# A change to a kernel

A Trainium2 kernel in raw Bass. Each change is traced through the code before it is run; then its result is given, and at the end why.

## The inputs

From the reference program:

~~~python
kernel_name = 'mk_adj_preln_d2_adj_512_576a16'
~~~

The reference program's inputs, by name, type and shape:

~~~text
x: float32 [4096, 512]
adj: float32 [4096, 4096]
L0_gnn_Wq: float32 [512, 512]
L0_gnn_bq: float32 [512]
L0_gnn_Wk: float32 [512, 512]
L0_gnn_bk: float32 [512]
L0_gnn_Wv: float32 [512, 512]
L0_gnn_bv: float32 [512]
L1_gnn_weight: float32 [512, 512]
L1_gnn_linear_i: float32 [1, 8, 64]
L1_gnn_linear_j: float32 [1, 8, 64]
~~~

## The kernel

This version passes the check below. Parts that the changes do not touch are left out, as marked.

~~~python
from contextlib import ExitStack
import concourse.bass as bass
from concourse import mybir
N, D, P = 4096, 512, 128
H, F = 8, 64
C = D // P
NT = N // P
BW = 512
NB = N // BW
Q = 4
NG = NT // Q
LAG = 2
SLOTS = 4
EPS = 1e-5
ALPHA = 0.2
BIG = 1e10
HALF = 0.5 / float(D) ** 0.5
G_UP = 1024.0
W_UP = 256.0
V_UP = 16.0
P_UP = 32768.0
class Count:
    def __init__(self, sem):
        self.sem, self.base, self.n = sem, 0, 0
    def inc(self, instruction, by=1):
        instruction.then_inc(self.sem, by)
        self.n += by
    def now(self):
        return self.base + self.n if self.n else self.base
    def enter(self, k, per):
        self.start, self.per = self.n, per
        self.base, self.n = k * per + self.start, 0
    def leave(self, times):
        assert self.n == self.per, (self.n, self.per)
        self.base, self.n = 0, self.start + times * self.per
class Tile:
    def __init__(self, k, off):
        self.t, self.par, self.n = 2 * k + off, off % 2, k + off // 2
def build(nc, x, adj, wq, bq, wk, bk, wv, bv, w1, lin_i, lin_j, out):
    f32, f16 = mybir.dt.float32, mybir.dt.float16
    i32, u32 = mybir.dt.int32, mybir.dt.uint32
    ALU, ACT, AX = mybir.AluOpType, mybir.ActivationFunctionType, mybir.AxisListType
    RMAX = bass.bass_isa.ReduceOp.max
    ds = bass.ds
    tt_dram = nc.dram_tensor("tt_scratch", (NT, P, 2 * C * P), f16, kind="Internal").ap()
    aijt_dram = nc.dram_tensor("aijt_scratch", (2 * H, N), f32, kind="Internal").ap()
    x1_dram = nc.dram_tensor("x1_scratch", (N, D), f32, kind="Internal").ap()
    wh_dram = nc.dram_tensor("wh_scratch", (N, D), f32, kind="Internal").ap()
    with ExitStack() as ctx:
        def sb(name, shape, dt):
            return ctx.enter_context(nc.sbuf_tensor(name, shape, dt))
        def sem(name):
            return ctx.enter_context(nc.semaphore(name))
# ... lines 54 to 58 left out
        gmat = sb("gmat", [P, 2, C, D], f16)
        w1p = sb("w1p", [P, 2, C, D], f16)
        wij = sb("wij", [P, 2, C, 2 * H], f16)
        xt = sb("xt", [P, 2, D], f32)
# ... lines 63 to 98 left out
        vraw = v[:, :, :, :].rearrange("p a b c -> p (a b c)").bitcast(f32)
        wraw = vraw[:, 0:4 * C * D].rearrange("p (m c n) -> p m c n", m=4, c=C)
        wt = vraw[:, 4 * C * D:6 * C * D].rearrange("p (m c n) -> p m c n", m=2, c=C)
        bkb = vraw[:, 6 * C * D:6 * C * D + C * P].rearrange("p (c n) -> p c n", c=C)
        linb = xt[:, :, :]
        w1lin = [vraw[:, 7 * C * D:8 * C * D].rearrange("p (c n) -> p c n", c=C), wraw[:, 1]]
        wvp = work[:, :].rearrange("p (a c n) -> p a c n", a=2, c=C)
        pt = work[:, :].rearrange("p (s a n) -> p s a n", s=SLOTS, a=2)
        split = gmat[:, :, :, :].rearrange("p a c n -> p (a c n)").rearrange("p (s a n) -> p s a n", s=SLOTS, a=2)
# ... lines 108 to 119 left out
        bank = [ctx.enter_context(nc.psum_tensor(f"bank{i}", [P, BW], f32)) for i in range(8)]
# ... lines 121 to 135 left out
        b_rows_in, bkcol_in, lin_in, bv_in = sem("b_rows_in"), sem("bkcol_in"), sem("lin_in"), sem("bv_in")
        w1lin_ok, wij_ok = sem("w1lin_ok"), sem("wij_ok")
        ident_ok, consts_ok, ident_0, u_ok = sem("ident_ok"), sem("consts_ok"), sem("ident_0"), sem("u_ok")
        wt_mm, wt_act, wt_dve, bkb_ok = sem("wt_mm"), sem("wt_act"), sem("wt_dve"), sem("bkb_ok")
        g_mm, fold_mm, g_hi, g_lo, fold_ok = sem("g_mm"), sem("fold_mm"), sem("g_hi"), sem("g_lo"), sem("fold_ok")
        r_ok = sem("r_ok")
        wv_hi, wv_lo, w1_hi, w1_lo = sem("wv_hi"), sem("wv_lo"), sem("w1_hi"), sem("w1_lo")
        xg_in = [sem("xg0_in"), sem("xg1_in")]
        x_stats, rstd_ok, h_ok, xg_used = sem("x_stats"), sem("rstd_ok"), sem("h_ok"), sem("xg_used")
        h_hi, h_lo = sem("h_hi"), sem("h_lo")
        ht_in = [sem(f"ht{q}_in") for q in range(Q)]
# ... lines 147 to 160 left out
        red_ok, redall_ok, flag_ok = sem("red_ok"), sem("redall_ok"), sem("flag_ok")
        x1all_in = [sem(f"x1all{g}_in") for g in range(NG)]
        gath_in = [sem(f"gath{g}_in") for g in range(NG)]
        sum_ok, out_out = sem("sum_ok"), sem("out_out")
        ajt_mm, ajt_ok, ajt_out = sem("ajt_mm"), sem("ajt_ok"), sem("ajt_out")
# ... lines 166 to 171 left out
        def general(eng):
            eng.wait_ge(flag_ok, 1)
            return eng.value_load(flag[0:1, 0:1], min_val=0, max_val=1) > 0
        LOOPS = NT // 2 - 1
        def main_phase(eng, step, counts=(), per=()):
# ... lines 177 to 179 left out
            step(Tile(0, 3), Tile(0, 2), Tile(0, 1))
            with eng.Fori(1, LOOPS) as k:
                for c, n in zip(counts, per):
                    c.enter(k - 1, n)
                step(Tile(k, 2), Tile(k, 1), Tile(k, 0))
                step(Tile(k, 3), Tile(k, 2), Tile(k, 1))
            for c, n in zip(counts, per):
                c.leave(LOOPS - 1)
            step(None, Tile(0, NT - 1), Tile(0, NT - 2))
            step(None, None, Tile(0, NT - 1))
        @block.sync
        def _(sp):
            def load_w(m, w):
                sp.dma_start(wraw[:, m], w.rearrange("(c p) n -> p c n", p=P)).then_inc(w_in[m], 16)
            def load_xg(g, par):
                sp.dma_start(xg[:, par], x_groups[g]).then_inc(xg_in[par], 16)
            def load_tb(t):
                sp.dma_start(tb[:, t].rearrange("p a c n -> p (a c n)"), tt_dram[t]).then_inc(tb_in[t], 16)
            def load_row(t):
                for g in range(NB):
                    sp.dma_start(rows[:, t, g * BW:(g + 1) * BW], adj_rows[t][:, g * BW:(g + 1) * BW])\
                        .then_inc(adj_in[t][g], 16)
                sp.dma_start(xt[:, t], x_rows[t]).then_inc(x_in[t], 16)
            load_w(0, wq)
            with nc.allow_non_contiguous_dma(reason="a vector of D floats, a feature to a partition"):
                sp.dma_start(bkcol[:, :], bk.rearrange("(c p) -> p c", p=P)).then_inc(bkcol_in, 16)
            load_w(1, wk)
# ... lines 207 to 215 left out
            def transpose_h(g):
                for q in range(Q):
                    sp.wait_ge(h_lo, Q * g + q + 1)
                    sp.sem_inc(sp_stood, 1)
                    sp.dma_start_transpose(
                        ht[:, :, :, ds((Q * g + q) * P, P)].rearrange("p a c n -> p (a c) n"),
                        hs[:, q].rearrange("p a n -> p (a n)")).then_inc(ht_in[q], 16)
            def reload_xg(g, par):
                sp.wait_ge(xg_used, Q * (g - 1))
                load_xg(g, par)
# ... lines 226 to 229 left out
            def group(g, par, more, load):
                if more:
                    transpose_h(g + 2)
                if load:
                    reload_xg(g + 4, par)
                sp.wait_ge(t_hi, C * g + C)
                sp.wait_ge(t_lo, C * g + C)
                sp.dma_start(tt_dram[ds(g * Q, Q)].rearrange("t p n -> p t n"),
                             tst[:, :, :, :, :].rearrange("p q a c n -> p q (a c n)")).then_inc(t_out, 16)
            for g in range(NG):
                group(g, g % 2, g + 2 < NG, g + 4 < NG)
                if g == 1:
                    sp.wait_ge(t_out, 16)
                    for t in range(2):
                        load_tb(t)
                if g == NG - 3:
                    sp.wait_ge(xg_used, NT)
                    sp.wait_ge(wij_ok, 1)
                    load_row(0)
            sp.wait_ge(t_out, 16 * NG)
            for q in range(Q):
                sp.wait_ge(ht_in[q], 16 * NG)
            load_row(1)
            def transpose(ta, g):
                sp.wait_ge(p_lo, NB * ta.t + g + 1)
                sp.sem_inc(sp_stood, 1)
                if not (isinstance(ta.t, int) and ta.t == 0 and g < SLOTS):
                    sp.wait_ge(av_done, NB * ta.t + g + 1 - SLOTS)
                    sp.sem_inc(sp_stood, 1)
                sp.dma_start_transpose(pt[:, g % SLOTS].rearrange("p a (b n) -> p (a b) n", n=P),
                                       split[:, g % SLOTS].rearrange("p a n -> p (a n)"))\
                    .then_inc(pt_in[g % SLOTS], 16)
            def transpose_h1(tl):
                sp.wait_ge(h1_lo, tl.t + 1)
                sp.sem_inc(sp_stood, 1)
                if not (isinstance(tl.t, int) and tl.t == 0):
                    sp.wait_ge(wh_mm, tl.t)
                    sp.sem_inc(sp_stood, 1)
                sp.dma_start_transpose(h1t[:, :, :, :].rearrange("p a c n -> p (a c) n"),
                                       h1s[:, :, :].rearrange("p a n -> p (a n)")).then_inc(h1t_in, 16)
            def step(tq, ta, tl, last=False):
                more = tq is not None and not last
                for g in range(NB):
                    if ta is not None:
                        transpose(ta, g)
                    if ta is not None and more:
                        sp.dma_start(rows[:, ta.par, g * BW:(g + 1) * BW],
                                     adj_rows[ta.t + 2][:, g * BW:(g + 1) * BW]).then_inc(adj_in[ta.par][g], 16)
                    if tl is not None and g == 1:
                        sp.wait_ge(x1_ok, tl.t + 1)
                        sp.dma_start(x1_rows[tl.t], x1[:, :]).then_inc(x1_out, 16)
                    if tl is not None and g == 3:
                        transpose_h1(tl)
                        if tq is not None:
                            sp.dma_start(xt[:, tl.par], x_rows[tl.t + 2]).then_inc(x_in[tl.par], 16)
                    if tl is not None and g == 6:
                        sp.wait_ge(wh_ok, tl.t + 1)
                        sp.dma_start(wh_rows[tl.t], whs[:, :]).then_inc(wh_out, 16)
                if more:
                    sp.wait_ge(qk_done, NB * (tq.t + 1))
                    sp.dma_start(tb[:, tq.par].rearrange("p a c n -> p (a c n)"), tt_dram[tq.t + 2])\
                        .then_inc(tb_in[tq.par], 16)
# ... lines 292 to 294 left out
            step(Tile(0, 3), Tile(0, 2), Tile(0, 1))
            with sp.Fori(1, LOOPS - 1) as k:
                step(Tile(k, 2), Tile(k, 1), Tile(k, 0))
                step(Tile(k, 3), Tile(k, 2), Tile(k, 1))
            tq, ta, tl = Tile(0, NT - 2), Tile(0, NT - 3), Tile(0, NT - 4)
            for g in range(NB):
                transpose(ta, g)
                sp.dma_start(rows[:, ta.par, g * BW:(g + 1) * BW],
                             adj_rows[ta.t + 2][:, g * BW:(g + 1) * BW]).then_inc(adj_in[ta.par][g], 16)
                if g == 1:
                    sp.wait_ge(x1_ok, tl.t + 1)
                    sp.dma_start(x1_rows[tl.t], x1[:, :]).then_inc(x1_out, 16)
                if g == 3:
                    transpose_h1(tl)
                    sp.dma_start(xt[:, tl.par], x_rows[tl.t + 2]).then_inc(x_in[tl.par], 16)
                if g == 6:
                    sp.wait_ge(wh_ok, tl.t + 1)
                    sp.dma_start(wh_rows[tl.t], whs[:, :]).then_inc(wh_out, 16)
            step(Tile(0, NT - 1), Tile(0, NT - 2), Tile(0, NT - 3), last=True)
            sp.wait_ge(qk_done, NB * NT)
            sp.wait_ge(x1_out, 16 * (NT - 2))
            for g in range(NG - 1):
                sp.dma_start(x1all[:, g * Q:(g + 1) * Q], x1_rows[g * Q:(g + 1) * Q].rearrange("t p n -> p t n"))\
                    .then_inc(x1all_in[g], 16)
            step(None, Tile(0, NT - 1), Tile(0, NT - 2))
            step(None, None, Tile(0, NT - 1))
            sp.wait_ge(x1_out, 16 * NT)
            sp.wait_ge(wh_out, 16 * NT)
            with sp.If(general(sp)):
                for g in range(NG - 1):
                    sp.wait_ge(x1all_in[g], 16)
                for b in range(C):
                    sp.wait_ge(ajt_ok, b + 1)
                    for n in range(NG):
                        t = NG * b + n
                        sp.dma_start(aijt_dram[:, t * P:(t + 1) * P],
                                     aijt[n * 2 * H:(n + 1) * 2 * H, b * P:(b + 1) * P]).then_inc(ajt_out, 16)
                sp.wait_ge(ajt_out, 16 * NT)
                sp.wait_ge(av_done, NB * NT)
                sp.dma_start(gath, wh_rows.rearrange("t p n -> p t n")).then_inc(gen_wh_in, 16)
                sp.wait_ge(p_lo, NB * NT)
                with sp.Fori(0, NT) as t:
                    sp.dma_start(offs, adj_rows[ds(t, 1)].rearrange("t p n -> p (t n)")).then_inc(gen_adj_in, 16)
                    sp.dma_start(x1[:, :], x1_rows[ds(t, 1)].rearrange("t p n -> p (t n)")).then_inc(gen_x1_in, 16)
                    for h in range(H):
                        if h >= 2:
                            sp.wait_ge(gen_sum, H * t + h - 1)
                        sp.dma_start(ajb[h % 2], aijt_dram[H + h:H + h + 1, :].rearrange("a n -> (a n)")
                                     .partition_broadcast(P)).then_inc(gen_aj_in[h % 2], 16)
                    sp.wait_ge(gen_y, H * t + H)
                    sp.dma_start(out_rows[ds(t, 1)].rearrange("t p n -> p (t n)"), y).then_inc(gen_out, 16)
                sp.wait_ge(gen_out, 16 * NT)
            with sp.Else():
                g = NG - 1
                sp.dma_start(x1all[:, g * Q:(g + 1) * Q], x1_rows[g * Q:(g + 1) * Q].rearrange("t p n -> p t n"))\
                    .then_inc(x1all_in[g], 16)
                for g in range(NG):
                    sp.wait_ge(sum_ok, g + 1)
                    sp.dma_start(out_rows[g * Q:(g + 1) * Q].rearrange("t p n -> p t n"),
                                 x1all[:, g * Q:(g + 1) * Q]).then_inc(out_out, 16)
                sp.wait_ge(out_out, 16 * NG)
        @block.gpsimd
        def _(pool):
            step_n = Count(pool_step)
            def settle():
                pool.wait_ge(pool_step, step_n.now())
            pool.memset(ident[:, :], 0.0).then_inc(ident_0, 1)
            pool.memset(mhalf[:, :], -0.5)
            pool.iota(block_base[:, :], pattern=[[BW, NB]], base=0, channel_multiplier=0,
                      allow_small_or_imprecise_dtypes=True).then_inc(consts_ok, 1)
            pool.wait_ge(ident_0, 1)
            pool.affine_select(out=ident[:, :], in_=ident[:, :], compare_op=ALU.not_equal, fill=1.0,
                               base=0, pattern=[[-1, P]], channel_multiplier=1).then_inc(ident_ok, 1)
            pool.wait_ge(consts_ok, 1)
            def rsqrt(n, stats_sem, value, done):
                pool.wait_ge(stats_sem, value)
                pool.sem_inc(pool_stood, 1)
                step_n.inc(nc.gpsimd.tensor_scalar(rstd[:, 0:n], mv[:, 0:n, 1], EPS, None, op0=ALU.add))
                settle()
                nc.gpsimd.tensor_tensor(rstd[:, 0:n], rstd[:, 0:n], mhalf[:, 0:n], ALU.pow).then_inc(done, 1)
            def t_low(g):
                for c in range(C):
                    pool.wait_ge(t_hi, 4 * g + c + 1)
                    nc.gpsimd.tensor_tensor(
                        tst[:, :, 1, c, :], ttmp[c % 2].rearrange("p (q n) -> p q n", q=Q),
                        tst[:, :, 0, c, :], ALU.subtract).then_inc(t_lo, 1)
            rsqrt(Q, x_stats, 1, rstd_ok)
            pool.wait_ge(w_in[3], 16)
            pool.wait_ge(lin_in, 16 * 2)
            nc.gpsimd.tensor_tensor(w1lin[0], wraw[:, 3], linb[:, 0].unsqueeze(1).broadcast_to([P, C, D]),
                                    ALU.mult).then_inc(w1lin_ok, 1)
            rsqrt(Q, x_stats, 2, rstd_ok)
            pool.wait_ge(wt_mm, 2 * C)
            pool.wait_ge(u_ok, 1)
            nc.gpsimd.tensor_tensor(w1lin[1], wraw[:, 3], linb[:, 1].unsqueeze(1).broadcast_to([P, C, D]),
                                    ALU.mult).then_inc(w1lin_ok, 1)
            pool.wait_ge(w1_hi, 1)
            pool.wait_ge(w1lin_ok, 2)
            step_n.inc(nc.gpsimd.tensor_scalar(wraw[:, 3], wraw[:, 3], W_UP, None, op0=ALU.mult))
            settle()
            nc.gpsimd.tensor_tensor(w1p[:, 1], wraw[:, 3], w1p[:, 0], ALU.subtract).then_inc(w1_lo, 1)
            with pool.Fori(0, NG - 2) as g:
                step_n.enter(g, 1)
                rsqrt(Q, x_stats, g + 3, rstd_ok)
                t_low(g)
            step_n.leave(NG - 2)
            t_low(NG - 2)
            t_low(NG - 1)
            def step(tq, ta, tl):
                if ta is None and tl is None:
                    pool.wait_ge(bv_in, 16)
                if ta is not None:
                    pool.wait_ge(x_in[ta.par], 16 * (ta.n + 1))
                    nc.gpsimd.tensor_tensor(xt[:, ta.par], xt[:, ta.par], bvb[:, :], ALU.add).then_inc(xb_ok, 1)
                if tl is not None:
                    rsqrt(1, x1_stats, tl.t + 1, rstd1_ok)
            main_phase(pool, step, (step_n,), (2,))
            pool.wait_ge(red_ok, 1)
            nc.gpsimd.partition_all_reduce(redall[:, :], red[:, :], P, RMAX).then_inc(redall_ok, 1)
            pool.wait_ge(wh_out, 16 * NT)
            with pool.If(general(pool)):
                pool.wait_ge(gen_out, 16 * NT)
            with pool.Else():
                pool.wait_ge(av_done, NB * NT)
                for t in range(NT):
                    pool.indirect_dma_start(out=gath[:, t], out_offset=None, in_=wh_dram[:, :],
                                            in_offset=bass.IndirectOffsetOnAxis(idx_all[:, t:t + 1], 0))\
                        .then_inc(gath_in[t // Q], 16)
        @block.scalar
        def _(act):
            for n in range(C + C // 2):
                act.wait_ge(wt_mm, n + 1)
                nc.scalar.activation(wt[:, n // C, n % C], wt_ps[n % 6][:, :], ACT.Copy).then_inc(wt_act, 1)
            def h_high(g, par, q):
                act.wait_ge(h_ok, Q * g + q + 1)
                if not (isinstance(g, int) and g == 0):
                    act.wait_ge(ht_in[q], 16 * g)
                nc.scalar.activation(hs[:, q, 0], xg[:, par, q], ACT.Relu).then_inc(h_hi, 1)
            def g_high(c):
                act.wait_ge(g_mm, c + 1)
                nc.scalar.activation(gmat[:, 0, c], g_ps[c][:, :], ACT.Copy, scale=HALF * G_UP).then_inc(g_hi, 1)
            def w_high(m, dst, done):
                act.wait_ge(w_in[m], 16)
                nc.scalar.activation(dst[:, 0], wraw[:, m], ACT.Copy, scale=W_UP).then_inc(done, 1)
            def group(g, par, more=True):
                for q in range(Q):
                    act.wait_ge(v_mm, Q * g + q + 1)
                    nc.scalar.activation(v[:, 0, ds(Q * g + q, 1), :].rearrange("p a n -> p (a n)"), v_ps[q][:, :],
                                         ACT.Copy, scale=V_UP / W_UP).then_inc(v_hi, 1)
                    if more and q < 2:
                        h_high(g + 2, par, q)
                for c in range(C):
                    act.wait_ge(t_tmp, C * g + c + 1)
                    if c == 0 and not (isinstance(g, int) and g == 0):
                        act.wait_ge(t_out, 16 * g)
                    nc.scalar.activation(tst[:, :, 0, c, :], ttmp[c % 2].rearrange("p (q n) -> p q n", q=Q),
                                         ACT.Copy).then_inc(t_hi, 1)
                    if more and c < 2:
                        h_high(g + 2, par, c + 2)
            for q in range(Q):
                h_high(0, 0, q)
            w_high(2, wvp, wv_hi)
            for c in range(C - 2):
                g_high(c)
            for q in range(Q):
                h_high(1, 1, q)
            for c in range(C - 2, C):
                g_high(c)
            w_high(3, w1p, w1_hi)
            group(0, 0)
            group(1, 1)
            act.wait_ge(wij_ok, 1)
            with act.Fori(1, NG // 2 - 1) as k:
                group(2 * k, 0)
                group(2 * k + 1, 1)
            group(NG - 2, 0, more=False)
            group(NG - 1, 1, more=False)
            def exps(ta, g):
                nc.scalar.activation(rows[:, ta.par, g * BW:(g + 1) * BW], rows[:, ta.par, g * BW:(g + 1) * BW],
                                     ACT.Exp, scale=2.0, bias=shift[:, ta.par:ta.par + 1],
                                     accum_out=sums[:, ta.par, g:g + 1]).then_inc(exp_done, 1)
            def step(tq, ta, tl):
                if ta is not None:
                    act.wait_ge(shift_ok, ta.t + 1)
                    exps(ta, 0)
                for g in range(NB):
                    if ta is not None:
                        if g + 1 < NB:
                            exps(ta, g + 1)
                        act.wait_ge(exp_done, NB * ta.t + g + 1)
                        if not (isinstance(ta.t, int) and ta.t == 0 and g < SLOTS):
                            act.wait_ge(pt_in[g % SLOTS], 16 * (NB // SLOTS * ta.t + g // SLOTS))
                        nc.scalar.activation(split[:, g % SLOTS, 0], rows[:, ta.par, g * BW:(g + 1) * BW],
                                             ACT.Copy, scale=P_UP)\
                            .then_inc(p_hi, 1)
                    if tl is not None and g == 2:
                        act.wait_ge(h1_ok, tl.t + 1)
                        act.wait_ge(h1t_in, 16 * tl.t)
                        nc.scalar.activation(h1s[:, 0], xt[:, tl.par], ACT.Relu).then_inc(h1_hi, 1)
                    if tl is not None and g == 5:
                        act.wait_ge(wh_mm, tl.t + 1)
                        act.wait_ge(wh_out, 16 * tl.t)
                        nc.scalar.activation(whs[:, :], wh_ps[:, :], ACT.Copy, scale=1.0 / W_UP).then_inc(wh_ok, 1)
            main_phase(act, step)
            with act.If(general(act)):
                def add(t, h):
                    act.wait_ge(gen_aj_in[h % 2], 16 * (H // 2 * t + h // 2 + 1))
                    if h >= 2:
                        act.wait_ge(gen_tr, NB * (H * t + h - 1))
                    nc.scalar.activation(terms[h % 2], ajb[h % 2], ACT.Identity,
                                         bias=aij[:, ds(t, 1), h:h + 1].rearrange("p a b -> p (a b)")).then_inc(gen_sum, 1)
                with act.Fori(0, NT) as t:
                    add(t, 0)
                    for h in range(H):
                        if h + 1 < H:
                            add(t, h + 1)
                        act.wait_ge(gen_shift, H * t + h + 1)
                        nc.scalar.activation(terms[h % 2], terms[h % 2], ACT.Exp, bias=shift[:, h % 2:h % 2 + 1],
                                             accum_out=sums[:, h % 2, 0:1]).then_inc(gen_exp, 1)
                        for g in range(NB):
                            act.wait_ge(gen_tr, NB * (H * t + h) + g + 1)
                            if NB * h + g >= 2:
                                act.wait_ge(gen_av, NB * (H * t + h) + g - 1)
                            nc.scalar.activation(ptf[:, g % 2], bank[g % 4][:, :], ACT.Copy).then_inc(gen_pt, 1)
                    act.wait_ge(gen_av, NB * H * (t + 1))
        @block.vector
        def _(dve):
            chain = Count(dve_step)
            def link(ins):
                chain.inc(ins)
            def settle():
                dve.wait_ge(dve_step, chain.now())
            def alone():
                dve.sem_inc(dve_stood, 1)
            def stats_of(g, par, uses):
                dve.wait_ge(xg_in[par], 16 * uses)
                for q in range(Q):
                    ins = nc.vector.bn_stats(stats[:, q], xg[:, par, q])
                link(ins)
                settle()
                alone()
                for q in range(Q):
                    ins = nc.vector.bn_aggr(mv[:, q], stats[:, q])
                ins.then_inc(x_stats, 1)
            def ln_apply(g, par, q):
                if q == 0:
                    dve.wait_ge(rstd_ok, g + 1)
                nc.vector.tensor_scalar(xg[:, par, q], xg[:, par, q], mv[:, q, 0:1], rstd[:, q:q + 1],
                                        op0=ALU.subtract, op1=ALU.mult).then_inc(h_ok, 1)
            def h_low(g, par, q):
                dve.wait_ge(h_hi, Q * g + q + 1)
                nc.vector.scalar_tensor_tensor(hs[:, q, 1], xg[:, par, q], 0.0, hs[:, q, 0],
                                               ALU.max, ALU.subtract).then_inc(h_lo, 1)
            def r_of(g, par, q):
                if not (isinstance(g, int) and g == 0 and q == 0):
                    dve.wait_ge(xg_used, Q * g + q)
                nc.vector.scalar_tensor_tensor(rtmp, xg[:, par, q], 0.0, w2b[:, :], ALU.max, ALU.mult,
                                               accum_out=r_all[:, ds(Q * g + q, 1)]).then_inc(xg_used, 1)
            def v_low(g, q):
                dve.wait_ge(v_hi, 4 * g + q + 1)
                nc.vector.scalar_tensor_tensor(
                    v[:, 1, ds(4 * g + q, 1), :].rearrange("p a n -> p (a n)"), v_ps[q][:, :], V_UP / W_UP,
                    v[:, 0, ds(4 * g + q, 1), :].rearrange("p a n -> p (a n)"), ALU.mult, ALU.subtract).then_inc(v_lo, 1)
            def t_evict(g, c):
                dve.wait_ge(t_mm, C * g + c + 1)
                if not (isinstance(g, int) and g == 0 and c < 2):
                    dve.wait_ge(t_lo, C * g + c - 1)
                nc.vector.tensor_scalar(ttmp[c % 2], t_ps[c % 2][:, :], 1.0 / G_UP, u_half[:, c:c + 1],
                                        op0=ALU.mult, op1=ALU.add).then_inc(t_tmp, 1)
            def group(g, par, uses=None):
                if uses is not None:
                    stats_of(g + 2, par, uses)
                for q in range(Q):
                    v_low(g, q)
                    if uses is not None and q < 2:
                        ln_apply(g + 2, par, q)
                    if uses is not None and q == 1:
                        h_low(g + 2, par, 0)
                        r_of(g + 2, par, 0)
                for c in range(C):
                    t_evict(g, c)
                    if uses is not None and c < C - 1:
                        if c < 2:
                            ln_apply(g + 2, par, c + 2)
                        h_low(g + 2, par, c + 1)
                        r_of(g + 2, par, c + 1)
            def g_low(c):
                dve.wait_ge(g_hi, c + 1)
                nc.vector.scalar_tensor_tensor(gmat[:, 1, c], g_ps[c][:, :], HALF * G_UP, gmat[:, 0, c],
                                               ALU.mult, ALU.subtract).then_inc(g_lo, 1)
            def fold_lin(n):
                dve.wait_ge(w1lin_ok, n + 1)
                for c in range(C):
                    ins = nc.vector.tensor_reduce(wijf[:, c, n * H:(n + 1) * H],
                                                  w1lin[n][:, c].rearrange("p (h f) -> p h f", h=H), AX.X, ALU.add)
                link(ins)
            dve.wait_ge(bkcol_in, 16)
            for c in range(C):
                last = nc.vector.tensor_copy(bkb[:, c], bkcol[:, c:c + 1].broadcast_to([P, P]))
            last.then_inc(bkb_ok, 1)
            for c in range(C // 2, C):
                dve.wait_ge(wt_mm, C + c + 1)
                nc.vector.tensor_copy(wt[:, 1, c], wt_ps[(C + c) % 6][:, :]).then_inc(wt_dve, 1)
            stats_of(0, 0, 1)
            for q in range(Q):
                ln_apply(0, 0, q)
            for q in range(Q):
                h_low(0, 0, q)
            dve.wait_ge(fold_mm, 1)
            nc.vector.tensor_scalar(w2b[:, :], fold_ps[:, :], HALF, None, op0=ALU.mult).then_inc(fold_ok, 1)
            dve.wait_ge(fold_ok, 1)
            for q in range(Q):
                r_of(0, 0, q)
            dve.wait_ge(wv_hi, 1)
            nc.vector.scalar_tensor_tensor(wvp[:, 1].rearrange("p c n -> p (c n)"), wraw[:, 2].rearrange("p c n -> p (c n)"),
                                           W_UP, wvp[:, 0].rearrange("p c n -> p (c n)"),
                                           ALU.mult, ALU.subtract).then_inc(wv_lo, 1)
            stats_of(1, 1, 1)
            for q in range(Q):
                ln_apply(1, 1, q)
            for c in range(C - 1):
                g_low(c)
            for q in range(Q):
                h_low(1, 1, q)
            g_low(C - 1)
            dve.wait_ge(b_rows_in, 16 * 2)
            dve.wait_ge(xg_used, Q)
            for c in range(C):
                link(nc.vector.scalar_tensor_tensor(rtmp, wraw[:, 1, c], HALF, bq_row, ALU.mult, ALU.mult,
                                                    accum_out=u_half[:, c:c + 1]))
                settle()
            nc.vector.scalar_tensor_tensor(rtmp, bk_row, HALF, bq_row, ALU.mult, ALU.mult,
                                           accum_out=c_half[:, :]).then_inc(u_ok, 1)
            dve.wait_ge(u_ok, 1)
            for q in range(Q):
                r_of(1, 1, q)
            group(0, 0, 2)
            fold_lin(0)
            group(1, 1, 2)
            fold_lin(1)
            settle()
            link(nc.vector.tensor_scalar(wij[:, 0], wijf[:, :, :], W_UP, None, op0=ALU.mult))
            settle()
            nc.vector.scalar_tensor_tensor(wij[:, 1], wijf[:, :, :], W_UP, wij[:, 0], ALU.mult, ALU.subtract)\
                .then_inc(wij_ok, 1)
            with dve.Fori(1, NG // 2 - 1) as k:
                chain.enter(k - 1, 2)
                group(2 * k, 0, k + 2)
                group(2 * k + 1, 1, k + 2)
            chain.leave(NG // 2 - 2)
            group(NG - 2, 0)
            group(NG - 1, 1)
            dve.wait_ge(xg_used, NT)
            nc.vector.tensor_scalar(r_all[:, :], r_all[:, :], c_half[:, 0:1], None, op0=ALU.add).then_inc(r_ok, 1)
            dve.wait_ge(r_ok, 1)
            def step(tq, ta, tl):
                if tl is not None:
                    dve.wait_ge(exp_done, NB * (tl.t + 1))
                    link(nc.vector.reduce_sum(tot[:, 0:1], sums[:, tl.par], AX.X))
                    settle()
                    link(nc.vector.tensor_scalar(tot[:, 1:2], tot[:, 0:1], P_UP * V_UP, None, op0=ALU.mult))
                    settle()
                    link(nc.vector.reciprocal(rinv[:, 0:1], tot[:, 1:2]))
                    settle()
                    dve.wait_ge(av_done, NB * (tl.t + 1))
                    dve.wait_ge(xb_ok, tl.t + 1)
                    dve.wait_ge(x1_out, 16 * tl.t)
                    nc.vector.scalar_tensor_tensor(x1[:, :], av_ps[:, :], rinv[:, 0:1], xt[:, tl.par],
                                                   ALU.mult, ALU.add).then_inc(x1_ok, 1)
                    dve.wait_ge(x1_ok, tl.t + 1)
                    link(nc.vector.bn_stats(stats[:, 0], x1[:, :]))
                    settle()
                    alone()
                    nc.vector.bn_aggr(mv[:, 0], stats[:, 0]).then_inc(x1_stats, 1)
                for g in range(NB):
                    if ta is not None:
                        dve.wait_ge(p_hi, NB * ta.t + g + 1)
                        nc.vector.scalar_tensor_tensor(split[:, g % SLOTS, 1], rows[:, ta.par, g * BW:(g + 1) * BW],
                                                       P_UP, split[:, g % SLOTS, 0],
                                                       ALU.mult, ALU.subtract).then_inc(p_lo, 1)
                    if tq is not None:
                        s = rows[:, tq.par, g * BW:(g + 1) * BW]
                        dve.wait_ge(adj_in[tq.par][g], 16 * (tq.n + 1))
                        alone()
                        link(nc.vector.max(cm[:, g], s))
                        settle()
                        alone()
                        nc.vector.max_index(ci[:, g], cm[:, g], s)
                        dve.wait_ge(qk_done, NB * tq.t + g + 1)
                        nc.vector.scalar_tensor_tensor(s, qk_ps[g % 4][:, :], r_all[:, ds(tq.t, 1)], s,
                                                       ALU.add, ALU.add).then_inc(s_done, 1)
                        dve.wait_ge(s_done, NB * tq.t + g + 1)
                        link(nc.vector.reduce_max(bmax[:, g:g + 1], s, AX.X))
                        if g == NB - 1:
                            settle()
                            link(nc.vector.reduce_max(rmax[:, :], bmax[:, :], AX.X))
                            settle()
                            nc.vector.tensor_scalar(shift[:, tq.par:tq.par + 1], rmax[:, :], -2.0, None,
                                                    op0=ALU.mult).then_inc(shift_ok, 1)
                    if tl is not None and g == 0:
                        dve.wait_ge(rstd1_ok, tl.t + 1)
                        nc.vector.tensor_scalar(xt[:, tl.par], x1[:, :], mv[:, 0, 0:1], rstd[:, 0:1],
                                                op0=ALU.subtract, op1=ALU.mult).then_inc(h1_ok, 1)
                    if tl is not None and g == 2:
                        dve.wait_ge(h1_hi, tl.t + 1)
                        nc.vector.scalar_tensor_tensor(h1s[:, 1], xt[:, tl.par], 0.0, h1s[:, 0],
                                                       ALU.max, ALU.subtract).then_inc(h1_lo, 1)
                    if tl is not None and g == 5:
                        dve.wait_ge(wh_mm, tl.t + 1)
                        nc.vector.tensor_scalar(aij[:, ds(tl.t, 1), :].rearrange("p a n -> p (a n)"),
                                                aij_ps[:, 0:2 * H], 1.0 / W_UP, None, op0=ALU.mult).then_inc(aij_ok, 1)
                if tq is not None:
                    settle()
                    alone()
                    link(nc.vector.max(top[:, :], cm[:, :, :].rearrange("p a b -> p (a b)")))
                    link(nc.vector.tensor_copy(cidx[:, :], ci[:, :, 0]))
                    settle()
                    nc.vector.tensor_scalar(ceq[:, :], cm[:, :, 0], top[:, 0:1], None, op0=ALU.is_equal)
                    link(nc.vector.tensor_tensor(cidx[:, :], cidx[:, :], block_base[:, :], ALU.add))
                    link(nc.vector.tensor_scalar(off2[:, :], top[:, 0:2], 1.0, BIG, op0=ALU.subtract, op1=ALU.mult))
                    settle()
                    link(nc.vector.tensor_tensor(cidx[:, :], cidx[:, :], ceq[:, :], ALU.mult))
                    link(nc.vector.tensor_tensor(gap_all[:, ds(tq.t, 1)], off2[:, 0:1], off2[:, 1:2], ALU.subtract))
                    settle()
                    link(nc.vector.reduce_max(idxf[:, :], cidx[:, :], AX.X))
                    settle()
                    link(nc.vector.tensor_copy(idx_all[:, ds(tq.t, 1)], idxf[:, :]))
            per_step = 4 + 2 * NB + 1 + 8
            main_phase(dve, step, (chain,), (2 * per_step,))
            dve.wait_ge(aij_ok, NT)
            settle()
            nc.vector.tensor_reduce(red[:, 0:1], gap_all[:, :], AX.X, ALU.min, negate=True)
            nc.vector.tensor_reduce(red[:, 1:2], aij[:, :, 0:H], AX.XY, ALU.max, apply_absolute_value=True)
# ... lines 728 to 730 left out
            link(nc.vector.tensor_tensor(flagf[:, 0:1], redall[:, 1:2], redall[:, 2:3], ALU.add))
            settle()
            link(nc.vector.tensor_scalar(flagf[:, 0:1], flagf[:, 0:1], 4.0, 200.0, op0=ALU.mult, op1=ALU.add))
            settle()
            link(nc.vector.tensor_tensor(flagf[:, 1:2], flagf[:, 0:1], redall[:, 0:1], ALU.add))
            settle()
            nc.vector.tensor_scalar(flag[:, :], flagf[:, 1:2], 0.0, None, op0=ALU.is_gt).then_inc(flag_ok, 1)
            with dve.If(general(dve)):
                for b in range(C):
                    dve.wait_ge(ajt_mm, b + 1)
                    if b == 0:
                        for g in range(NG - 1):
                            dve.wait_ge(x1all_in[g], 16)
                    nc.vector.tensor_copy(aijt[:, b * P:(b + 1) * P], bank[b][:, 0:P]).then_inc(ajt_ok, 1)
                def front(t, h):
                    s = terms[h % 2]
                    dve.wait_ge(gen_sum, H * t + h + 1)
                    gen.inc(nc.vector.scalar_tensor_tensor(s, s, ALPHA, s, ALU.mult, ALU.max))
                    dve.wait_ge(gen_step, gen.now())
                    gen.inc(nc.vector.tensor_tensor(s, s, offs, ALU.add))
                    dve.wait_ge(gen_step, gen.now())
                    gen.inc(nc.vector.reduce_max(rmax[:, :], s, AX.X))
                    dve.wait_ge(gen_step, gen.now())
                    nc.vector.tensor_scalar(shift[:, h % 2:h % 2 + 1], rmax[:, :], -1.0, None, op0=ALU.mult)\
                        .then_inc(gen_shift, 1)
                def back(t, h):
                    dve.wait_ge(gen_exp, H * t + h + 1)
                    gen.inc(nc.vector.reciprocal(rinv[:, h % 2:h % 2 + 1], sums[:, h % 2, 0:1]))
                    dve.wait_ge(gen_step, gen.now())
                    dve.wait_ge(gen_av, NB * (H * t + h + 1))
                    o = slice(h * F, (h + 1) * F)
                    nc.vector.scalar_tensor_tensor(y[:, o], bank[4 + h % 2][:, 0:F], rinv[:, h % 2:h % 2 + 1], x1[:, o],
                                                   ALU.mult, ALU.add).then_inc(gen_y, 1)
                gen = Count(gen_step)
                with dve.Fori(0, NT) as t:
                    gen.enter(t, 1 + 4 * H)
                    dve.wait_ge(gen_adj_in, 16 * (t + 1))
                    gen.inc(nc.vector.tensor_scalar(offs, offs, 1.0, BIG, op0=ALU.subtract, op1=ALU.mult))
                    dve.wait_ge(gen_step, gen.now())
                    dve.wait_ge(gen_x1_in, 16 * (t + 1))
# ... lines 771 to 775 left out
                    dve.wait_ge(gen_out, 16 * (t + 1))
                gen.leave(NT)
            with dve.Else():
                for g in range(NG):
                    dve.wait_ge(x1all_in[g], 16)
                    dve.wait_ge(gath_in[g], 16 * Q)
# ... lines 782 to 784 left out
        def _(pe):
            def split_mm(dst, parts, cs, first=True, last=True):
                for n, c in enumerate(cs):
                    (ah, al), (bh, bl) = parts(c)
                    for m, (a, b) in enumerate(((ah, bh), (ah, bl), (al, bh))):
                        ins = nc.tensor.matmul(dst, a, b, start=first and n == 0 and m == 0,
                                               stop=last and n == len(cs) - 1 and m == 2)
                return ins
            pe.wait_ge(ident_ok, 1)
            for m in range(2):
                pe.wait_ge(w_in[m], 16)
                for dq in range(C):
# ... lines 797 to 799 left out
                    for c in range(C):
                        ins = nc.tensor.transpose(wt_ps[n % 6][:, c * P:(c + 1) * P],
                                                  wraw[:, m, c, dq * P:(dq + 1) * P], ident[:, :])
                    ins.then_inc(wt_mm, 1)
            pe.wait_ge(wt_act, C + C // 2)
            pe.wait_ge(wt_dve, C // 2)
# ... lines 806 to 814 left out
            def group(g):
                for q in range(Q):
                    pe.wait_ge(ht_in[q], 16 * (g + 1))
                    if not (isinstance(g, int) and g == 0):
                        pe.wait_ge(v_lo, Q * g + q + 1 - Q)
                    elif q >= 2:
                        pe.wait_ge(g_lo, q - 1)
                    i = ds((Q * g + q) * P, P)
                    split_mm(v_ps[q][:, :],
                             lambda c: ((ht[:, 0, c, i], ht[:, 1, c, i]), (wvp[:, 0, c], wvp[:, 1, c])),
                             range(C)).then_inc(v_mm, 1)
                if isinstance(g, int) and g == 0:
                    pe.wait_ge(g_lo, C)
                    pe.wait_ge(fold_ok, 1)
                for c in range(C):
                    if not (isinstance(g, int) and g == 0 and c < 2):
                        pe.wait_ge(t_tmp, C * g + c - 1)
                    i = ds(g * BW, BW)
                    o = slice(c * P, (c + 1) * P)
                    split_mm(t_ps[c % 2][:, :],
                             lambda d: ((gmat[:, 0, d, o], gmat[:, 1, d, o]), (ht[:, 0, d, i], ht[:, 1, d, i])),
                             range(C)).then_inc(t_mm, 1)
            pe.wait_ge(wv_lo, 1)
            group(0)
            with pe.Fori(1, NG) as g:
                group(g)
            def step(tq, ta, tl):
                for g in range(NB):
                    if tq is not None:
                        if g == 0:
                            pe.wait_ge(tb_in[tq.par], 16 * (tq.n + 1))
                        if isinstance(tq.t, int) and tq.t == 0:
                            if g == 0:
                                pe.wait_ge(v_lo, NT)
                        if not (isinstance(tq.t, int) and tq.t == 0 and g < 4):
                            pe.wait_ge(s_done, NB * tq.t + g - 3)
                        j = slice(g * BW, (g + 1) * BW)
                        split_mm(qk_ps[g % 4][:, :],
                                 lambda c: ((tb[:, tq.par, 0, c], tb[:, tq.par, 1, c]), (ht[:, 0, c, j], ht[:, 1, c, j])),
                                 range(C)).then_inc(qk_done, 1)
                    if ta is not None:
                        if isinstance(ta.t, int) and ta.t == 0 and g == 0:
                            pe.wait_ge(t_tmp, NT)
                            pe.wait_ge(w1_lo, 1)
                            pe.wait_ge(wij_ok, 1)
                        if g >= LAG:
                            product(ta, g - LAG)
                    if tl is not None and g == 4:
                        pe.wait_ge(h1t_in, 16 * (tl.t + 1))
                        pe.wait_ge(aij_ok, tl.t)
                        pe.wait_ge(wh_ok, tl.t)
                        split_mm(wh_ps[:, :], lambda c: ((h1t[:, 0, c], h1t[:, 1, c]), (w1p[:, 0, c], w1p[:, 1, c])),
                                 range(C))
                        split_mm(aij_ps[:, 0:2 * H],
                                 lambda c: ((h1t[:, 0, c], h1t[:, 1, c]), (wij[:, 0, c], wij[:, 1, c])),
                                 range(C)).then_inc(wh_mm, 1)
                if ta is not None:
                    for g in range(NB - LAG, NB):
                        product(ta, g)
            def product(ta, g):
                pe.wait_ge(pt_in[g % SLOTS], 16 * (NB // SLOTS * ta.t + g // SLOTS + 1))
                if g == 0:
                    pe.wait_ge(x1_ok, ta.t)
                for b in range(BW // P):
                    j = g * (BW // P) + b
                    o = slice(b * P, (b + 1) * P)
                    ins = split_mm(av_ps[:, :],
                                   lambda c: ((pt[:, g % SLOTS, 0, o], pt[:, g % SLOTS, 1, o]), (v[:, 0, j], v[:, 1, j])),
                                   range(1), first=j == 0, last=j == NT - 1)
                ins.then_inc(av_done, 1)
            main_phase(pe, step)
            with pe.If(general(pe)):
                pe.wait_ge(aij_ok, NT)
                pe.wait_ge(s_done, NB * NT)
# ... lines 889 to 894 left out
                pe.wait_ge(gen_wh_in, 16)
                with pe.Fori(0, NT) as t:
                    for h in range(H):
                        pe.wait_ge(gen_exp, H * t + h + 1)
# ... lines 899 to 917 left out
_INS = ['x', 'adj', 'L0_gnn_Wq', 'L0_gnn_bq', 'L0_gnn_Wk', 'L0_gnn_bk', 'L0_gnn_Wv', 'L0_gnn_bv',
        'L1_gnn_weight', 'L1_gnn_linear_i', 'L1_gnn_linear_j']
_OUTS = [((N, D), 'float32')]
def kernel(**inputs):
    import numpy as _np
    import concourse.bacc as _bacc
    from concourse import mybir as _mybir
    from concourse.bass_utils import run_bass_kernel_spmd as _run
    nc = _bacc.Bacc("TRN2", target_bir_lowering=False, num_devices=1)
    arrays, args = {}, []
    for name in _INS:
        a = _np.ascontiguousarray(inputs[name])
        arrays[f"in_{name}_dram"] = a
        args.append(nc.dram_tensor(f"in_{name}_dram", a.shape, _mybir.dt.from_np(a.dtype), kind="ExternalInput").ap())
    for i, (shape, dtype) in enumerate(_OUTS):
        dt = _mybir.dt.from_np(_np.dtype(dtype))
        args.append(nc.dram_tensor(f"out_{i}_dram", shape, dt, kind="ExternalOutput").ap())
# ... lines 935 to 938 left out
~~~

## The check

Each version is built for the chip and then run in the instruction-level simulator with its race detector on. The run must end, and the outputs must be finite and agree with the reference within bounds. A version can fail by a data race, a semaphore race, a deadlock, NaN or inf, wrong values, a read of memory that it has not written, or a refusal by the build. The simulator fills memory that was never written with NaN and refuses most reads of bytes that still belong to an earlier tile.

## Change 1, to the kernel above

~~~diff
--- before.py
+++ after.py
@@ -384,20 +384,16 @@
             nc.gpsimd.tensor_tensor(w1lin[0], wraw[:, 3], linb[:, 0].unsqueeze(1).broadcast_to([P, C, D]),
                                     ALU.mult).then_inc(w1lin_ok, 1)
             rsqrt(Q, x_stats, 2, rstd_ok)
-            pool.wait_ge(wt_mm, 2 * C)
+            rsqrt(Q, x_stats, 3, rstd_ok)
             pool.wait_ge(u_ok, 1)
             nc.gpsimd.tensor_tensor(w1lin[1], wraw[:, 3], linb[:, 1].unsqueeze(1).broadcast_to([P, C, D]),
                                     ALU.mult).then_inc(w1lin_ok, 1)
-            pool.wait_ge(w1_hi, 1)
-            pool.wait_ge(w1lin_ok, 2)
-            step_n.inc(nc.gpsimd.tensor_scalar(wraw[:, 3], wraw[:, 3], W_UP, None, op0=ALU.mult))
-            settle()
-            nc.gpsimd.tensor_tensor(w1p[:, 1], wraw[:, 3], w1p[:, 0], ALU.subtract).then_inc(w1_lo, 1)
-            with pool.Fori(0, NG - 2) as g:
-                step_n.enter(g, 1)
+            t_low(0)
+            with pool.Fori(1, NG - 2) as g:
+                step_n.enter(g - 1, 1)
                 rsqrt(Q, x_stats, g + 3, rstd_ok)
                 t_low(g)
-            step_n.leave(NG - 2)
+            step_n.leave(NG - 3)
             t_low(NG - 2)
             t_low(NG - 1)
             def step(tq, ta, tl):
@@ -582,6 +578,11 @@
                 dve.wait_ge(g_hi, c + 1)
                 nc.vector.scalar_tensor_tensor(gmat[:, 1, c], g_ps[c][:, :], HALF * G_UP, gmat[:, 0, c],
                                                ALU.mult, ALU.subtract).then_inc(g_lo, 1)
+            def split_low(m, dst, done):
+                nc.vector.scalar_tensor_tensor(dst[:, 1].rearrange("p c n -> p (c n)"),
+                                               wraw[:, m].rearrange("p c n -> p (c n)"), W_UP,
+                                               dst[:, 0].rearrange("p c n -> p (c n)"),
+                                               ALU.mult, ALU.subtract).then_inc(done, 1)
             def fold_lin(n):
                 dve.wait_ge(w1lin_ok, n + 1)
                 for c in range(C):
@@ -606,9 +607,7 @@
             for q in range(Q):
                 r_of(0, 0, q)
             dve.wait_ge(wv_hi, 1)
-            nc.vector.scalar_tensor_tensor(wvp[:, 1].rearrange("p c n -> p (c n)"), wraw[:, 2].rearrange("p c n -> p (c n)"),
-                                           W_UP, wvp[:, 0].rearrange("p c n -> p (c n)"),
-                                           ALU.mult, ALU.subtract).then_inc(wv_lo, 1)
+            split_low(2, wvp, wv_lo)
             stats_of(1, 1, 1)
             for q in range(Q):
                 ln_apply(1, 1, q)
@@ -629,6 +628,8 @@
             for q in range(Q):
                 r_of(1, 1, q)
             group(0, 0, 2)
+            dve.wait_ge(w1_hi, 1)
+            split_low(3, w1p, w1_lo)
             fold_lin(0)
             group(1, 1, 2)
             fold_lin(1)
~~~

### Trace

1. Hunks in order.
 - Pool prologue: `pool.wait_ge(wt_mm, 2 * C)` becomes `rsqrt(Q, x_stats, 3, rstd_ok)`. This touches `mv`, `rstd`, `pool_step`, `pool_stood` and `rstd_ok`.
 - Pool: the in-place scaling of `wraw[:, 3]`, the subtraction into `w1p[:, 1]` and the waits on `w1_hi` and `w1lin_ok` 2 go.
 - Pool: `t_low(0)` is peeled, the loop runs from 1, with `enter(g - 1, 1)` and `leave(NG - 3)`.
 - Vector: new helper `split_low(m, dst, done)`. The `wvp` split is called through it.
 - Vector: after `group(0, 0, 2)` a wait on `w1_hi` and `split_low(3, w1p, w1_lo)`.

2. Pool counter. Here NT = 32 and NG = 8. Three prologue `rsqrt` calls bring `step_n.n` to 1, 2, 3, and each `settle()` waits for that value. In the loop, g = 1 gives base 0 + 3, and its `rsqrt` waits for 4. At g = 3 the base is 5 and the wait is 6. At g = 5, the last trip, the base is 7 and the wait is 8. `leave(5)` sets n = 3 + 5 = 8, and the increments issued are 3 + 5 = 8. The old total was 9, because the removed `W_UP` scaling also counted, but main_phase starts from the current n, so no constant is left behind. `pool_stood` still gets eight increments before the main phase.

3. Trips of `rsqrt` and `t_low`. `x_stats` waits are 1, 2, 3 in the prologue and g + 3 = 4 to 8 in the loop, so eight in all, matching `stats_of` for groups 0 to 7. `t_low` runs for 0, then 1 to 5, then 6 and 7. `t_lo` therefore still reaches 32 in the same order.

4. Does the early third `rsqrt` overwrite `rstd` that is still in use? `x_stats` reaches 3 on the last `bn_aggr` of `stats_of(2, 0, 2)`. Vector issues this after `ln_apply(1, 1, q)`, and `stats_of` has a `settle()` on a later `bn_stats` before it. The Trainium skill states Vector is a strict FIFO. The relation between value 3 and this `rsqrt` is the one the loop's g = 0 trip had. On Pool, the earlier `pow` into `rstd` is ordered too: `ln_apply(1, 1, 0)` waited for `rstd_ok` 2 before `x_stats` 3 could rise. Closed.

5. The removed `wt_mm` wait: `w1lin[1]` is `wraw[:, 1]`, which the tensor engine reads in its transposes. Can Pool write it too soon? Pool still has `pool.wait_ge(u_ok, 1)`. Vector's copies run `dve.wait_ge(wt_mm, C + c + 1)` for c = 2, 3, hence 7 and 8, and 8 is 2 * C. Only later on that queue does Vector issue the instruction that increments `u_ok`. So `u_ok` 1 implies `wt_mm` 8, and every transpose is complete. Vector's own reads, `wraw[:, 1, c]` in the `u_half` loop, are each followed by `settle()` before the `u_ok` instruction. The dropped wait is covered by that chain.

6. `wraw[:, 3]`. Its readers are now ACT's `w_high(3, w1p, w1_hi)`, Pool's two `w1lin` products and Vector's `split_low`. No one scales it in place, so the removed `w1lin_ok` 2 and `w1_hi` waits on Pool have no write left to protect. Does Vector see the raw weight rather than an already scaled one? Yes: with the scaling gone it multiplies by `W_UP` itself, and the value is w * 256 minus the f16 high part, the same number as before. Arrival: ACT waited for `w_in[3]` before incrementing `w1_hi`, and Vector waits for `w1_hi`.

7. The overlay with `v`. `v[:, 0]` covers f32 columns 0 to 8191 of `vraw`, and `wraw[:, 3]` is 6144 to 8191, that is tiles 24 to 31. `wraw[:, 1]` is 2048 to 4095, tiles 8 to 15. ACT's groups 0 and 1 write tiles 0 to 7, which lie over `wraw[:, 0]` only. Before group 2 ACT has `act.wait_ge(wij_ok, 1)`. Vector issues `split_low(3, ...)` and both folds before `wij_ok`, and `fold_lin(1)` waits for `w1lin_ok` 2, so Pool's late read of `wraw[:, 3]` and write of `wraw[:, 1]` are finished as well. `v_low` for groups 6 and 7 reaches `w1lin[0]` (14336 to 16383) only after `fold_lin(0)` and `wij_ok`. No overlap is unordered.

8. `linb[:, 1]` is `xt[:, 1]`, read by the moved second product. SP waits for `wij_ok` before `load_row(0)`, and `load_row(1)` follows on the same queue. That closes it through `w1lin_ok` 2.

9. Can the new order deadlock? Pool now waits for `x_stats` 3 before the second product. Vector produces 3 at the head of `group(0, 0, 2)`, after `u_ok`. It needs `xg_in[0]` 32, whose SP reload rests on `xg_used`, not on `w1lin_ok`. The only wait on `w1lin_ok` 2 is `fold_lin(1)`, after `group(1, 1, 2)`. Inside group 0, Vector waits for `rstd_ok` 3 (given first now) and for `t_lo` 1 and 2 at c = 2, 3. Pool reaches `t_low(0)` after `u_ok` and the product, both free. ACT's `w_high(3, ...)` stands before its `group(0, 0)`, so `w1_hi` is met by the time Vector asks. Group 1 needs `rstd_ok` 4, which Pool gives at g = 1 after `t_low(0)`; that needs `t_hi` 4 from ACT's group 0, fed by Vector's group 0. No cycle appears.

10. `w1_lo` and the operands. It has one increment, now from Vector; the tensor engine waits for 1 before its first product, before any read of `w1p`. All operands of `split_low` are in SBUF, each flattened to 2048 elements, and the `wvp` call expands to the same instruction as before. Vector's `chain` is not touched, so its counts hold. Some declarations and the tensor engine's fold are left out; no printed line aliases `w1p`.

11. Weighing. Counts agree, each removed wait has a remaining chain or no hazard left, and no cycle was found. The riskiest access is Pool's write of `wraw[:, 1]` without its `wt_mm` wait, closed by `pool.wait_ge(u_ok, 1)` behind Vector's wait for `wt_mm` 8. The forecast is a pass.

Verdict before the run: it passes the check (chance of passing: 95 in 100).

### Result

The version passed the check.

## Why change 1 passed

A near version deadlocked:

~~~text
DeadlockException: Deadlock detected!
simulate(): machine quiescent with 49 timeline(s) still parked — deadlock:
  core 0 I-1042: parked on SemWait { wait: SyncWait { sync_type: semaphore, id: 145, ant_name: Some("t_hi"), wait_mode: sem_ge_imm, wait_value: Some(25), wait_reg: None }, receive_overhead_ns: 35 }
  core 0 I-1456: parked on SemWait { wait: SyncWait { sync_type: semaphore, id: 132, ant_name: Some("h_ok"), wait_mode: sem_ge_reg, wait_value: None, wait_reg: Some("Activation_tmp_1452") }, receive_overhead_ns: 4 }
[cut]
~~~

From that version to this one:

~~~diff
--- before.py
+++ after.py
@@ -390,5 +390,5 @@
                                     ALU.mult).then_inc(w1lin_ok, 1)
             t_low(0)
-            with pool.Fori(1, NG - 3) as g:
+            with pool.Fori(1, NG - 2) as g:
                 step_n.enter(g - 1, 1)
                 rsqrt(Q, x_stats, g + 3, rstd_ok)
~~~

The easiest break was Pool's reshaped loop. With NG = 8, the third `rsqrt` and `t_low(0)` leave the loop, so `with pool.Fori(1, NG - 2) as g:` must still cover g = 1 to 5. Three prologue calls and five trips give eight `rstd_ok` increments, that is `rstd_ok` 8. `t_low` runs for 0, 1 to 5, 6 and 7.

The near version stopped at `NG - 3`, so g = 5 was lost, with its wait for `x_stats` 8 and its `t_low(5)`. Pool went straight to `t_low(NG - 2)`, whose first wait is 4 * 6 + 0 + 1 = 25. That is the printed `t_hi` wait, and no other printed wait asks for that value. Vector's `ln_apply(7, ...)` then lacks `rstd_ok` 8, so ACT, in `group(5)`, likely stands in `h_high(7, ...)`, matching the parked `h_ok` wait. ACT cannot raise `t_hi` to 25, and no instruction left on Pool raises `rstd_ok` to 8, so the engines stay parked. The message gives the waits; the code gives the cause.

The other risk, Pool writing `wraw[:, 1]` without its `wt_mm` wait, is closed through `u_ok`: Vector issues that increment after its wait for `wt_mm` 8. Neither version was run on a chip.

The trace in hindsight. Steps 2, 3 and 9 decided it: five loop trips, counter 8, `t_low` for every group, and Pool giving `rstd_ok` 4 after `t_low(0)`. Step 5 closed the removed `wt_mm` wait by waits 7 and 8 ahead of `u_ok`. Step 9 rested partly on left-out SP lines for the first `xg` loads, and step 10 on left-out tensor-engine lines and declarations. The pass shows that, in the simulator, these hid no race or deadlock.

To carry over. When a trip of a counted loop is peeled into the prologue, list the group indices served before, in and after the loop, and check that every semaphore value the other engines wait for is still produced.
